# A change to a kernel

A Trainium2 kernel in raw Bass. Each change is traced through the code before it is run; then its result is given, and at the end why.

## The inputs

From the reference program:

~~~python
kernel_name = 'mk_conv_preact_d2_conv_nhwc1024_r4_2fc4df'
~~~

The reference program's inputs, by name, type and shape:

~~~text
x: float32 [4, 16, 16, 256]
L0_conv_w_in: float32 [8, 16]
L0_conv_w_qk: float32 [256, 128]
L0_conv_w_out: float32 [16, 8]
L0_conv_rel_bias: float32 [32, 8]
L1_conv_w_qkv: float32 [768, 256]
L1_conv_w_out: float32 [256, 256]
~~~

## The kernel

This version passes the check below. Parts that the changes do not touch are left out, as marked.

~~~python
import math
from contextlib import ExitStack
import numpy as np
import concourse.bass as bass
from concourse import mybir
F32 = mybir.dt.float32
F32R = mybir.dt.float32r
ALU = mybir.AluOpType
ACT = mybir.ActivationFunctionType
AX = mybir.AxisListType
P = 128
BATCH, HEIGHT, WIDTH, CH = 4, 16, 16, 256
TOK = HEIGHT * WIDTH
TT = TOK // P
CT = CH // P
HD = 16
HA = 8
HB = 16
CHUNK = 4 * WIDTH
NCH = TOK // CHUNK
GRP = 32
GC = CH // GRP
EPS = 1e-5
SCALE = HD ** -0.5
LOWEST = float(np.finfo(np.float32).min)
NBUCKET = 32
MAXDIST = 32
UNITS = 2 * BATCH
BLK = 8
BW = 512
TOEP = CH + P
NDIAG = 512
C_ID, C_GRP, C_SUB, C_HEAD, C_QUAD, C_HALF, C_PAIR, C_LOW = (0, P, 2 * P) + tuple(2 * P + HD + n for n in (0, 8, 12, 14, 18))
C_END = C_LOW + 1
# ... lines 35 to 46 left out
    half, exact = NBUCKET // 2, NBUCKET // 4
# ... lines 48 to 52 left out
def build(nc, x, w_in, w_qk, w_outa, rel_bias, w_qkv, w_outb, consts, buckets, out):
    with ExitStack() as ctx:
        def sb(name, shape, dt=F32):
            return ctx.enter_context(nc.sbuf_tensor(name, shape, dt))
        def sem(name):
            return ctx.enter_context(nc.semaphore(name))
        X = sb("X", [P, BATCH, TT, CH])
# ... lines 60 to 80 left out
        WinK = sb("WinK", [P, TT, P])
        WoutK = sb("WoutK", [P, TT, P])
        WQ = sb("WQ", [P, 2, P])
        WK = sb("WK", [P, 2, P])
        WT = sb("WT", [P, CT, 3 * CH])
        WoT = sb("WoT", [P, 2, CH])
        XR = sb("XR", [P, CH])
        QH = sb("QH", [P, 2, CH], F32R)
        Qst = sb("Qst", [P, 3, 2, CH], F32R)
        MRING = 11
        QM = sb("QM", [P, MRING, CH], F32R)
        KH = sb("KH", [P, 3, 2, CH], F32R)
        KL = sb("KL", [P, 3, 2, CH], F32R)
        VA = sb("VA", [P, 3, 2, HA, 32])
        XT = sb("XT", [P, CT, TOK])
# ... lines 96 to 105 left out
        KORDER = (0, 0, 1, 2, 3, 2, 1)
        WINDOW = (0, 1, 5, 3)
# ... lines 108 to 110 left out
        QRING = 3
        Qk = sb("Qk", [P, QRING, BW])
        VB = sb("VB", [P, 3, NCH, HB, 32])
        PT = sb("PT", [P, BLK, BW])
# ... lines 115 to 117 left out
        NM = sb("NM", [P, 2, 32])
        DRING = 3
        D = sb("D", [P, DRING, BW], F32R)
        OS = sb("OS", [P, 2, BW])
        RC = sb("RC", [P, 2, 16])
        ON = sb("ON", [P, 2, 2, P])
        OT = sb("OT", [P, 2, 2, P])
        Y = sb("Y", [P, 2, CH])
        bank = [ctx.enter_context(nc.psum_tensor(f"bank{n}", [P, BW], F32)) for n in range(8)]
        S_BANK, Z_BANK, O_BANK, F_BANK, G_BANK = 0, 2, 4, 6, 7
        rows = nc.dram_tensor("bias_rows", (HA, NDIAG), F32, kind="Internal").ap()
# ... lines 129 to 132 left out
        TPARTS = 4
# ... lines 134 to 161 left out
        def is_a(i):
            return i < BATCH
        def halves(i):
            return i + 1 if is_a(i) else BATCH + 2 * (i - BATCH + 1)
        def grouped(t, b):
            return t[:, b].rearrange("p t (g c) -> p t g c", c=GC)
        def spread(t, b):
            return t[:, b].unsqueeze(1).unsqueeze(3).to_broadcast([P, TT, GRP, GC])
        def v_total(i):
            return i + 1 if is_a(i) else BATCH + 2 * (i - BATCH + 1)
        AHEAD = 2
        GROUPS = [(0, 1), (1, 2), (2, BATCH)]
        SUM_BANK = [O_BANK + 1, O_BANK, O_BANK + 1]
        @block.sync
        def _(sp):
# ... lines 177 to 188 left out
            sp.dma_start(woutb, w_outb.rearrange("(a p) c -> p a c", p=P)).then_inc(woutb_in, 16)
            for i in range(BATCH, UNITS):
                for cp in range(2):
                    n = halves(i - 1) + cp + 1
# ... lines 193 to 197 left out
        def _(pool):
# ... lines 199 to 212 left out
            def center(g):
                pool.wait_ge(mu_ready, g)
                for b in range(*GROUPS[g]):
                    nc.gpsimd.tensor_tensor(grouped(Xc, b), grouped(X, b), spread(Mu, b), op=ALU.subtract).then_inc(cent_pool, 1)
            def scale(g, b):
                pool.wait_ge(rs_ready, g + 1)
                nc.gpsimd.tensor_tensor(grouped(Xn, b)[:, :, ::-1, ::-1], grouped(Xc, b), spread(Rs, b), op=ALU.mult).then_inc(xn_pool, 1)
            def diagonal(i, u):
                idx = i * BLK + u
                pool.wait_ge(max_ready, idx + 1)
                if idx >= DRING:
                    pool.wait_ge(z_done, idx - DRING + 1)
                nc.gpsimd.tensor_tensor(D[:, idx % DRING, 0:CH].rearrange("p (h q) -> p h q", h=2),
                                        con[:, C_ID:C_ID + P].unsqueeze(1).to_broadcast([P, 2, P]),
                                        NM[:, i % 2, 2 * u:2 * u + 2].unsqueeze(2).to_broadcast([P, 2, P]), op=ALU.mult).then_inc(da_ready, 1)
# ... lines 228 to 239 left out
            def scale_b(b):
                if b:
                    pool.wait_ge(xt_ready, b)
                pool.wait_ge(gve_ready, b + 1)
                nc.gpsimd.tensor_tensor(grs[:], gve[:], mhalf[:], op=ALU.pow).then_inc(grs_ready, 1)
# ... lines 245 to 258 left out
            center(2)
            for i in range(UNITS + 1):
                for u in range(BLK):
                    ahead = (i - 1) * BLK + u + AHEAD
                    if 0 <= ahead < BATCH * BLK:
                        diagonal(ahead // BLK, ahead % BLK)
                    if BATCH * BLK <= ahead < UNITS * BLK:
                        head_queries(ahead // BLK, ahead % BLK)
                    if i == 0 and u == BLK - 1:
                        scale(2, 2)
                    if i == 1 and u == 0:
                        scale(2, 3)
                    if BATCH <= i + 1 < UNITS and u == 3:
                        scale_b(i + 1 - BATCH)
                    if BATCH <= i < UNITS and u == 1:
                        window_values(i - BATCH)
        @block.tensor
        def _(pe):
# ... lines 277 to 286 left out
            def bias_rows():
                pe.wait_ge(rb_in, 16)
                pe.wait_ge(hot_in, 16)
                nc.tensor.matmul(bank[Z_BANK + 1][0:HA, :], rb[:], hot, start=True, stop=True).then_inc(diag_done, 1)
            def query_key_weights():
                pe.wait_ge(con_in, 16)
                pe.wait_ge(wqk_in, 16)
                for a in range(2):
                    last = nc.tensor.transpose(bank[S_BANK][:, a * P:(a + 1) * P], wqk[:, a, :], ident)
                last.then_inc(wqk_done, 1)
# ... lines 297 to 306 left out
            def moments(g, which, ready, done):
                b0, b1 = GROUPS[g]
                pe.wait_ge(ready, g + 1)
                if g == 2:
                    pe.wait_ge(rs_ready, 1)
                col = 256 * which
                for t in range(TT):
                    last = nc.tensor.matmul(bank[SUM_BANK[g]][:, col:col + (b1 - b0) * GRP], avg[:],
                                            Part[:, which, b0:b1, t, :], start=(t == 0), stop=(t == TT - 1))
                last.then_inc(done, 1)
            def wait_bank_f(i):
                if i > 0:
                    if is_a(i - 1):
                        pe.wait_ge(k_ready, i)
                    else:
                        pe.wait_ge(v_ready, v_total(i - 1))
            def project_a(i, step):
                f = bank[G_BANK if step % 2 else F_BANK]
                if step == 0:
                    if i == 0:
                        pe.wait_ge(xn_dve, 1)
                        pe.wait_ge(small_ready, 2)
                    else:
                        pe.wait_ge(xn_pool, i)
                    wait_bank_f(i)
                    for t in range(TT):
                        last = nc.tensor.matmul(f[:, 0:CH], WinK[:, t, :], Xn[:, i, t, :], start=(t == 0), stop=(t == TT - 1))
                    last.then_inc(xr_done, 1)
                if step == 1:
                    if i == 0:
                        pe.wait_ge(wqk_ready, 2)
                    else:
                        pe.wait_ge(v_ready, v_total(i - 1))
                    pe.wait_ge(xr_ready, i + 1)
                    for t in range(2):
                        last = nc.tensor.matmul(f[:, t * CH:(t + 1) * CH], WQ[:, t, :], XR[:, ::-1], start=True, stop=True)
                    last.then_inc(q_done, 1)
                if step == 2:
                    for t in range(2):
                        last = nc.tensor.matmul(f[:, t * CH:(t + 1) * CH], WK[:, t, :], XR[:], start=True, stop=True)
                    last.then_inc(k_done, 1)
                if step == 3:
                    pe.wait_ge(q_ready, i + 1)
                    for m in range(2):
                        for t in range(TT):
                            last = nc.tensor.matmul(f[:, m * P:(m + 1) * P], Xn[:, i, t, m * P:(m + 1) * P], WinK[:, t, :],
                                                    start=(t == 0), stop=(t == TT - 1))
                    last.then_inc(v_done, 1)
            def project_b(i, step):
                b = i - BATCH
                f, m = bank[F_BANK], bank[G_BANK]
                if step == 0:
                    pe.wait_ge(res_ready, b + 1)
                    wait_bank_f(i)
                    for k in range(CT):
                        for t in range(TT):
                            last = nc.tensor.transpose(f[:, k * TOK + t * P:k * TOK + (t + 1) * P],
                                                       X1[:, b, t, k * P:(k + 1) * P], ident)
                    last.then_inc(xt_done, 1)
                if step == 1:
                    pe.wait_ge(agg_ready, b + 1)
                    if b:
                        pe.wait_ge(kh_ready, i)
                    else:
                        pe.wait_ge(v_ready, v_total(i - 1))
                    nc.tensor.matmul(m[:, 0:CT], con[:, C_GRP:C_GRP + P], agg[:, :, 0], start=True, stop=True).then_inc(gm_done, 1)
                if step == 2:
                    pe.wait_ge(mom_ready, b + 1)
                    nc.tensor.matmul(m[:, 4:4 + CT], con[:, C_GRP:C_GRP + P], mom[:], start=True, stop=True).then_inc(gv_done, 1)
                if step in (3, 4):
                    if step == 3:
                        pe.wait_ge(xt_ready, b + 1)
                        pe.wait_ge(wb_ready, 4)
                    else:
                        f = m
                        pe.wait_ge(gve_ready, b + 1)
                    for g in range(2):
                        for k in range(CT):
                            col = (step - 3) * CH + g * P
                            last = nc.tensor.matmul(f[:, g * TOK:(g + 1) * TOK], WT[:, k, col:col + P], XT[:, k, :],
                                                    start=(k == 0), stop=(k == CT - 1))
                    last.then_inc(q_done if step == 3 else k_done, 1)
                if step == 5:
                    pe.wait_ge(qh_ready, i + 1)
                    for t in range(TT):
                        for k in range(CT):
                            last = nc.tensor.matmul(f[:, t * CH:(t + 1) * CH], XT[:, k, t * P:(t + 1) * P], WT[:, k, 2 * CH:],
                                                    start=(k == 0), stop=(k == CT - 1))
                    last.then_inc(v_done, 1)
# ... lines 396 to 413 left out
                                        start=True, stop=True)
            def shifted_a(i, u):
                z = bank[Z_BANK + u % 2]
                n, q = i % 3, u // 4
                zs = z[:].rearrange("p (s n) -> p s n", s=2)
                nc.tensor.matmul(z[:], minus[:], D[:, (i * BLK + u) % DRING, 0:CH].unsqueeze(1).to_broadcast([P, 2, CH]),
                                 start=True, stop=False, skip_group_check=True)
                for s in range(2):
                    for keys in (KH, KL):
                        last = nc.tensor.matmul(zs[:, s, :], keys[:, n, q, s * P:(s + 1) * P], QM[:, (i * BLK + u) % MRING, :],
                                                start=False, stop=(s == 1 and keys is KL), skip_group_check=True)
                return last
            def shifted_b(i, u):
                z = bank[Z_BANK + u % 2]
                b = i - BATCH
                c, g = u // 2, u % 2
                nc.tensor.matmul(z[:], minus[:], D[:, (i * BLK + u) % DRING, :], start=True, stop=False, skip_group_check=True)
                pe.wait_ge(qk_ready, b * BLK + u + 1)
                w = WINDOW[c] * CHUNK
                return nc.tensor.matmul(z[:], Kf[:, b % 3, g, w:w + 2 * CHUNK], Qk[:, (b * BLK + u) % QRING, :],
                                        start=False, stop=True, skip_group_check=True)
            def scores(i, u):
                idx = i * BLK + u
                if u == 0:
                    pe.wait_ge(q_ready, i + 1)
                    if is_a(i):
                        pe.wait_ge(k_ready, i + 1)
                if idx >= 2:
                    pe.wait_ge(max_ready, idx - 1)
                (scores_a if is_a(i) else scores_b)(i, u).then_inc(s_done, 1)
            def shifted(i, u):
                idx = i * BLK + u
                if is_a(i):
                    pe.wait_ge(da_ready, idx + 1)
                else:
                    pe.wait_ge(d_ready, idx - BATCH * BLK + 1)
                if not is_a(i) and u == 0:
                    pe.wait_ge(kh_ready, i + 1)
                if idx >= 2:
                    pe.wait_ge(p_ready, idx - 1)
                (shifted_a if is_a(i) else shifted_b)(i, u).then_inc(z_done, 1)
            def values(i, half):
                o = bank[O_BANK + half]
                pe.wait_ge(p_ready, i * BLK + 4 * (half + 1))
                if half == 0:
                    if is_a(i):
                        pe.wait_ge(v_ready, v_total(i))
                        if i == 0:
                            pe.wait_ge(fills, 1)
                    else:
                        pe.wait_ge(vx_ready, 3 * (i - BATCH + 1))
                    if i == 0:
                        pe.wait_ge(wb_ready, 4)
                        pe.wait_ge(rs_ready, 3)
                if i > 0:
                    if half == 0 or not is_a(i - 1):
                        pe.wait_ge(res_ready, halves(i - 1) - (0 if is_a(i - 1) else 1 - half))
                    else:
                        pe.wait_ge(ot_ready, halves(i - 1))
                if is_a(i):
                    for mt in range(2):
                        for hh in range(4):
                            last = nc.tensor.matmul(o[32 * hh:32 * hh + 32, 0:CH], VA[:, i % 3, mt, 4 * half + hh, :],
                                                    PT[:, 4 * half + hh, mt * CH:(mt + 1) * CH],
                                                    start=(mt == 0), stop=(mt == 1))
                else:
                    for j in range(4):
                        for c2 in range(2):
                            for hh in range(4):
                                h = 4 * j + hh
                                col = j * P + c2 * CHUNK
                                last = nc.tensor.matmul(o[32 * hh:32 * hh + 32, col:col + CHUNK],
                                                        VB[:, (i - BATCH) % 3, 2 * half + c2, h, :],
                                                        PT[:, 4 * half + 2 * c2 + j // 2, hh * P + j % 2 * CHUNK:hh * P + (j % 2 + 1) * CHUNK],
                                                        start=True, stop=True)
                last.then_inc(pv_done, 1)
            def finish(i, half, step):
                n = halves(i - 1) + (half if not is_a(i) else 0) if i else 0
                o = bank[O_BANK + half]
                if step == 0:
                    if is_a(i):
                        pe.wait_ge(os_ready, 2 * (i + 1))
                        for nt in range(2):
                            for q in range(2):
                                col = (2 * nt + q) * P
                                last = nc.tensor.transpose(o[:, col:col + P], OS[:, q, nt * P:(nt + 1) * P], ident)
                    else:
                        pe.wait_ge(os_ready, 2 * i + half + 1)
                        for j in range(4):
                            last = nc.tensor.transpose(o[:, j * P:(j + 1) * P], OS[:, half, j * P:(j + 1) * P], ident)
                    last.then_inc(t1_done, 1)
                if step == 1:
                    pe.wait_ge(on_ready, n + 1)
                    t2 = bank[O_BANK + 1] if is_a(i) else o
                    for k in range(2):
                        src = ON[:, k, 0, :] if is_a(i) else ON[:, half, k, :]
                        last = nc.tensor.transpose(t2[:, k * P:(k + 1) * P], src, ident)
                    last.then_inc(t2_done, 1)
                if step == 2:
                    pe.wait_ge(ot_ready, n + 1)
                    if is_a(i):
                        for t in range(TT):
                            last = nc.tensor.matmul(o[:, t * CH:(t + 1) * CH], WoutK[:, t, :],
                                                    OT[:, 0, :, :].rearrange("p a b -> p (a b)"), start=True, stop=True)
                    else:
                        for g in range(2):
                            last = nc.tensor.matmul(o[:, 0:CH], OT[:, half, g, :], WoT[:, g, :], start=(g == 0), stop=(g == 1))
                    last.then_inc(f_done, 1)
            def weights_b(n):
                if n == 0:
                    pe.wait_ge(wqkv_in, 16)
                    pe.wait_ge(rs_ready, 2)
                else:
                    pe.wait_ge(wb_ready, n)
                if n == 3:
                    pe.wait_ge(woutb_in, 16)
                for m in range(4):
                    if n < 3:
                        src = wqkv[:, 2 * n + m % 2, (m // 2) * P:(m // 2 + 1) * P]
                    else:
                        src = woutb[:, m % 2, (m // 2) * P:(m // 2 + 1) * P]
                    last = nc.tensor.transpose(bank[O_BANK][:, m * P:(m + 1) * P], src, ident)
                last.then_inc(wb_done, 1)
            pe.wait_ge(dve_fills, 1)
            moments(0, 0, part_ready, mean_done)
            bias_rows()
            query_key_weights()
            moments(0, 1, part2_ready, var_done)
            small_weights()
            moments(1, 0, part_ready, mean_done)
            project_a(0, 0)
            project_a(0, 1)
            project_a(0, 2)
            moments(1, 1, part2_ready, var_done)
            query_bias(0)
            query_bias(1)
            project_a(0, 3)
            pe.wait_ge(rounded, 1)
            for i in range(UNITS + 2):
                for u in range(BLK):
                    if i < UNITS:
                        scores(i, u)
                    if i == 0:
                        if u + 2 < HA:
                            query_bias(u + 2)
                        if u in (1, 3, 5, 7):
                            weights_b(u // 2)
                        if u == 0:
                            moments(2, 0, part_ready, mean_done)
                        if u == 5:
                            moments(2, 1, part2_ready, var_done)
                    if 0 < i <= UNITS:
                        shifted(i - 1, u)
                    if 1 < i <= UNITS + 1:
                        if is_a(i - 2):
                            if u == 1:
                                values(i - 2, 1)
                            if u in (2, 4, 5):
                                finish(i - 2, 0, (2, 4, 5).index(u))
                        else:
                            if u in (0, 1):
                                finish(i - 2, 0, u + 1)
                            if u == 0:
                                values(i - 2, 1)
                            if u in (2, 4, 5):
                                finish(i - 2, 1, (2, 4, 5).index(u))
                    if i + 1 < BATCH and u in (1, 3, 4, 6):
                        project_a(i + 1, (1, 3, 4, 6).index(u))
                    if BATCH <= i + 1 < UNITS and u in (0, 2, 4, 5, 6):
                        project_b(i + 1, (0, 2, 4, 5, 6).index(u) + 1)
                    if BATCH <= i + 2 < UNITS and u == 7:
                        project_b(i + 2, 0)
                    if 0 < i <= UNITS:
                        if u == 6:
                            values(i - 1, 0)
                        if not is_a(i - 1) and u == 7:
                            finish(i - 1, 0, 0)
        @block.vector
        def _(dve):
            V = nc.vector
            V.memset(avg[:], 1.0 / (TOK * GC)).then_inc(dve_fills, 1)
            V.memset(eps[:], EPS).then_inc(dve_fills, 1)
            def part_sums(g, src, which, done):
                b0, b1 = GROUPS[g]
                V.tensor_reduce(Part[:, which, b0:b1].rearrange("p b t g -> p (b t g)"),
                                src[:, b0:b1].rearrange("p b t (g c) -> p (b t g) c", c=GC), AX.X, ALU.add).then_inc(done, 1)
            def norm_x(g, step):
                b0, b1 = GROUPS[g]
                m = bank[SUM_BANK[g]]
                if step == 0:
                    for b in range(b0, b1):
                        dve.wait_ge(x_in[b], 16)
                    part_sums(g, X, 0, part_ready)
                if step == 1:
                    dve.wait_ge(mean_done, g + 1)
                    if g == 0:
                        mean = m[:, 0:GRP].unsqueeze(1).unsqueeze(3).to_broadcast([P, TT, GRP, GC])
                        V.tensor_tensor(grouped(Xc, 0), grouped(X, 0), mean, op=ALU.subtract).then_inc(cent_ready, 1)
                    else:
                        V.tensor_copy(Mu[:, b0:b1].rearrange("p b g -> p (b g)"), m[:, 0:(b1 - b0) * GRP]).then_inc(mu_ready, 1)
                if step == 2:
                    dve.wait_ge(sq_ready, b1)
                    part_sums(g, Sq, 1, part2_ready)
                if step == 3:
                    dve.wait_ge(sd_ready, g + 1)
                    V.reciprocal(Rs[:, b0:b1], Sd[:, b0:b1]).then_inc(rs_ready, 1)
                    if g == 0:
                        dve.wait_ge(rs_ready, 1)
                        V.tensor_tensor(grouped(Xn, 0)[:, :, ::-1, ::-1], grouped(Xc, 0), spread(Rs, 0), op=ALU.mult).then_inc(xn_dve, 1)
            def small_weights():
                dve.wait_ge(con_in, 16)
                dve.wait_ge(small_done, 1)
                sub = con[:, C_SUB:C_SUB + HD]
                small = bank[Z_BANK]
                V.tensor_tensor(WinK[:].rearrange("p t (h f) -> p (t h) f", f=HD),
                                small[:, 0:TT * HA].unsqueeze(2).to_broadcast([P, TT * HA, HD]),
                                sub.unsqueeze(1).to_broadcast([P, TT * HA, HD]), op=ALU.mult).then_inc(small_ready, 1)
                V.tensor_tensor(WoutK[:].rearrange("p t (c f) -> p (t c) f", f=WIDTH),
                                small[:, 64:64 + HEIGHT].unsqueeze(2).to_broadcast([P, HEIGHT, WIDTH]),
                                sub.unsqueeze(1).to_broadcast([P, HEIGHT, WIDTH]), op=ALU.mult).then_inc(small_ready, 1)
            def query_key_weights():
                dve.wait_ge(wqk_done, 1)
                for k, w in enumerate((WQ, WK)):
                    src = bank[S_BANK][:, 0:2 * P].rearrange("p (h k d) -> p h k d", k=2, d=HD)[:, :, k, :]
                    V.tensor_copy(w[:].rearrange("p t (h r d) -> p (t h) r d", r=2, d=HD),
                                  src.unsqueeze(2).to_broadcast([P, HA, 2, HD])).then_inc(wqk_ready, 1)
            def queries_keys(i, which):
                if is_a(i):
                    f = bank[G_BANK if which == 0 else F_BANK]
                    if which == 0:
                        if i >= 3:
                            dve.wait_ge(z_done, BLK * (i - 2))
                        dve.wait_ge(qh_ready, i + 1)
                        V.scalar_tensor_tensor(Qst[:, i % 3].rearrange("p t n -> p (t n)"),
                                               QH[:].rearrange("p t n -> p (t n)").bitcast(F32), con[:, C_LOW:C_LOW + 1], f[:],
                                               ALU.mult, ALU.add).then_inc(q_ready, 1)
                    else:
                        dve.wait_ge(kh_ready, i + 1)
                        V.tensor_tensor(KL[:, i % 3].rearrange("p t n -> p (t n)"), f[:],
                                        KH[:, i % 3].rearrange("p t n -> p (t n)").bitcast(F32), op=ALU.subtract).then_inc(k_ready, 1)
                else:
                    b = i - BATCH
                    if which == 0:
                        dve.wait_ge(qh_ready, i + 1)
                        if b >= 2:
                            dve.wait_ge(s_done, BLK * (i - 1))
                        for v in range(2):
                            last = V.tensor_scalar(Qs[:, b % 2, :, :, v, :], Qn[:, b % 3].rearrange("p g (c q) -> p g c q", c=NCH),
                                                   con[:, C_HALF + v:C_HALF + v + 1], None, ALU.mult)
                        last.then_inc(q_ready, 1)
            def head_keys(i, g):
                b = i - BATCH
                dve.wait_ge(kh_ready, i + 1)
                if b:
                    dve.wait_ge(s_done, BLK * (i - 1) + 7 + g)
                for a in range(4):
                    last = V.tensor_scalar(Km[:, g, a, :], Kf[:, b % 3, g, CHUNK:CHUNK + TOK],
                                           con[:, C_QUAD + a:C_QUAD + a + 1], None, ALU.mult)
                last.then_inc(km_ready, 1)
            def value_rows(i):
                f = bank[G_BANK if is_a(i) else F_BANK]
                dve.wait_ge(v_done, i + 1)
                if is_a(i):
                    if i >= 3:
                        dve.wait_ge(pv_done, 2 * (i - 2))
                    V.tensor_copy(VA[:, i % 3, :, :, 0:HD], f[:, 0:2 * P].rearrange("p (m h d) -> p m h d", m=2, d=HD)).then_inc(v_ready, 1)
                else:
                    b = i - BATCH
                    if b == 0:
                        dve.wait_ge(fills, 11)
                    if b >= 3:
                        dve.wait_ge(pv_done, 2 * (i - 2))
                        dve.wait_ge(vx_ready, 3 * (b - 2))
                    for t in range(TT):
                        V.tensor_copy(VB[:, b % 3, 2 * t + 1, :, 0:HD],
                                      f[:, t * CH:(t + 1) * CH].rearrange("p (h d) -> p h d", d=HD)).then_inc(v_ready, 1)
            def norm_b(b, step):
                m = bank[G_BANK]
                c0 = 4 * b
                if step == 0:
                    dve.wait_ge(xt_done, b + 1)
                    for k in range(CT):
                        V.bn_stats(bst[:, k, :], bank[F_BANK][:, k * TOK:(k + 1) * TOK]).then_inc(stat_step, 1)
                    dve.wait_ge(stat_step, c0 + 2)
                    if b:
                        dve.wait_ge(gm_done, b)
                    for k in range(CT):
                        last = V.bn_aggr(agg[:, k, :], bst[:, k, :])
                    last.then_inc(agg_ready, 1)
                if step == 1:
                    dve.wait_ge(gm_done, b + 1)
                    V.tensor_copy(gm[:], m[:, 0:CT]).then_inc(stat_step, 1)
                    dve.wait_ge(agg_ready, b + 1)
                    dve.wait_ge(stat_step, c0 + 3)
                    V.tensor_tensor(dev[:], agg[:, :, 0], gm[:], op=ALU.subtract).then_inc(stat_step, 1)
                    dve.wait_ge(stat_step, c0 + 4)
                    V.tensor_tensor(dsq[:], dev[:], dev[:], op=ALU.mult).then_inc(mom_step, 1)
                    dve.wait_ge(mom_step, b + 1)
                    V.tensor_tensor(mom[:], dsq[:], agg[:, :, 1], op=ALU.add).then_inc(mom_ready, 1)
                if step == 2:
                    dve.wait_ge(gv_done, b + 1)
                    V.tensor_scalar(gve[:], m[:, 4:4 + CT], EPS, None, ALU.add).then_inc(gve_ready, 1)
                if step == 3:
                    dve.wait_ge(grs_ready, b + 1)
                    V.scalar_tensor_tensor(gnb[:], gm[:], -1.0, grs[:], ALU.mult, ALU.mult).then_inc(gnb_ready, 1)
            def block_max(i, u):
                dve.wait_ge(s_done, i * BLK + u + 1)
                s = bank[S_BANK + u % 2]
                if i >= 2 and is_a(i - 2):
                    dve.wait_ge(da_ready, (i - 2) * BLK + u + 1)
                elif i >= 2:
                    dve.wait_ge(d_ready, (i - 2 - BATCH) * BLK + u + 1)
                if is_a(i):
                    if i == 0:
                        dve.wait_ge(tq_ready, u + 1)
                    for nt in range(2):
                        half = s[:, nt * CH:(nt + 1) * CH]
                        last = V.tensor_tensor_reduce(half, half, Tq[:, u, nt * P:nt * P + CH],
                                                      1.0, LOWEST, ALU.add, ALU.max, NM[:, i % 2, 2 * u + nt:2 * u + nt + 1])
                    last.then_inc(max_ready, 1)
                else:
                    V.tensor_reduce(NM[:, i % 2, 4 * u:4 * u + 4], s[:].rearrange("p (h m) -> p h m", h=4), AX.X, ALU.max).then_inc(max_ready, 1)
            def diagonal(i, u):
                idx = i * BLK + u
                n = 4
                dve.wait_ge(max_ready, idx + 1)
                dve.wait_ge(z_done, idx - DRING + 1)
                V.tensor_tensor(D[:, idx % DRING, 0:n * P].rearrange("p (h q) -> p h q", h=n),
                                con[:, C_ID:C_ID + P].unsqueeze(1).to_broadcast([P, n, P]),
                                NM[:, i % 2, n * u:n * u + n].unsqueeze(2).to_broadcast([P, n, P]), op=ALU.mult).then_inc(d_ready, 1)
            def biased(i, u):
                z = bank[Z_BANK + u % 2][:].rearrange("p (s n) -> p s n", s=2)
                dve.wait_ge(z_done, i * BLK + u + 1)
                strip = Tk[:, u, :]
                strip = bass.AP(strip.tensor, strip.offset, [strip.ap[0], [P, 2], [1, CH]])
                V.tensor_tensor(z, z, strip, op=ALU.add).then_inc(zb_ready, 1)
            def divide(i, half):
                n = (halves(i - 1) if i else 0) + (0 if is_a(i) else half)
                o = bank[O_BANK + half]
                dve.wait_ge(t1_done, n + 1)
                V.reciprocal(RC[:, half, :], o[:].rearrange("p (a z) -> p a z", z=32)[:, :, HD]).then_inc(rc_ready, 1)
                dve.wait_ge(rc_ready, n + 1)
                if is_a(i):
                    V.tensor_tensor(ON[:, :, 0, :].rearrange("p n (h d) -> p n h d", d=HD),
                                    o[:].rearrange("p (n h z) -> p n h z", n=2, z=32)[:, :, :, 0:HD],
                                    RC[:, half, :].rearrange("p (n h) -> p n h", n=2).unsqueeze(3).to_broadcast([P, 2, HA, HD]),
                                    op=ALU.mult).then_inc(on_ready, 1)
                else:
                    V.tensor_tensor(ON[:, half].rearrange("p g (h d) -> p (g h) d", d=HD),
                                    o[:].rearrange("p (h z) -> p h z", z=32)[:, :, 0:HD],
                                    RC[:, half, :].unsqueeze(2).to_broadcast([P, HB, HD]), op=ALU.mult).then_inc(on_ready, 1)
            def residual(i, half):
                n = (halves(i - 1) if i else 0) + (0 if is_a(i) else half)
                o = bank[O_BANK + half]
                dve.wait_ge(f_done, n + 1)
                if is_a(i):
                    V.tensor_tensor(X1[:, i].rearrange("p t c -> p (t c)"), o[:], X[:, i].rearrange("p t c -> p (t c)"),
                                    op=ALU.add).then_inc(res_ready, 1)
                else:
                    b = i - BATCH
                    if b:
                        dve.wait_ge(y_out[half], 16 * b)
                    V.tensor_tensor(Y[:, half], o[:, 0:CH], X1[:, b, half, :], op=ALU.add).then_inc(res_ready, 1)
            norm_x(0, 0)
            norm_x(0, 1)
            dve.wait_ge(diag_done, 1)
            V.tensor_copy(diag, bank[Z_BANK + 1][0:HA, :]).then_inc(diag_ready, 1)
            norm_x(0, 2)
            norm_x(1, 0)
            query_key_weights()
            norm_x(0, 3)
            small_weights()
            norm_x(1, 1)
            V.tensor_scalar(minus[:], con[:, C_ID:C_ID + P], 0.0, -1.0, ALU.mult, ALU.add).then_inc(rounded, 1)
            norm_x(1, 2)
            queries_keys(0, 0)
            queries_keys(0, 1)
            norm_x(1, 3)
            norm_x(2, 0)
            value_rows(0)
            for i in range(UNITS + 2):
                for u in range(BLK):
                    ahead = (i - 1) * BLK + u + AHEAD
                    if BATCH * BLK <= ahead < UNITS * BLK:
                        diagonal(ahead // BLK, ahead % BLK)
                    if i < UNITS:
                        block_max(i, u)
                    if 0 < i <= BATCH:
                        biased(i - 1, u)
                    if i == 0:
                        if u == 0:
                            norm_x(2, 1)
                        if u == 4:
                            norm_x(2, 2)
                        if u == 6:
                            norm_x(2, 3)
                    if 1 < i <= UNITS + 1:
                        if u == 1 and not is_a(i - 2):
                            residual(i - 2, 0)
                        if u == 2:
                            divide(i - 2, 0 if is_a(i - 2) else 1)
                        if u == 5:
                            residual(i - 2, 0 if is_a(i - 2) else 1)
                    if i + 1 < BATCH:
                        if u == 3:
                            queries_keys(i + 1, 0)
                        if u == 5:
                            queries_keys(i + 1, 1)
                        if u == 6:
                            value_rows(i + 1)
                    if BATCH <= i + 1 < UNITS:
                        if u in (0, 2, 3):
                            norm_b(i + 1 - BATCH, (0, 2, 3).index(u) + 1)
                        if u == 4:
                            queries_keys(i + 1, 0)
                        if u == 6:
                            head_keys(i + 1, 0)
                            value_rows(i + 1)
                        if u == 7:
                            head_keys(i + 1, 1)
                    if BATCH <= i + 2 < UNITS and u == 7:
                        norm_b(i + 2 - BATCH, 0)
                    if 0 < i <= UNITS and not is_a(i - 1) and u == 7:
                        divide(i - 1, 0)
        @block.scalar
        def _(act):
            A = nc.scalar
            act.dma_start(con[:], consts).then_inc(con_in, 16)
            act.dma_start(win[:], w_in).then_inc(win_in, 16)
            act.dma_start(wouta[:], w_outa).then_inc(wouta_in, 16)
            act.dma_start(wqk[:], w_qk.rearrange("(a p) c -> p a c", p=P)).then_inc(wqk_in, 16)
            act.wait_ge(dve_fills, 2)
            A.activation(warm[:, 0:1], eps[:], ACT.Sqrt)
            def squares(b):
                if b == 0:
                    act.wait_ge(cent_ready, 1)
                else:
                    act.wait_ge(cent_pool, b)
                A.activation(Sq[:, b], Xc[:, b], ACT.Square).then_inc(sq_ready, 1)
            def deviation(g):
                b0, b1 = GROUPS[g]
                act.wait_ge(var_done, g + 1)
                A.activation(Sd[:, b0:b1].rearrange("p b g -> p (b g)"), bank[SUM_BANK[g]][:, 256:256 + (b1 - b0) * GRP],
                             ACT.Sqrt, bias=eps[:]).then_inc(sd_ready, 1)
            def weights_b(n):
                act.wait_ge(wb_done, n + 1)
                src = bank[O_BANK][:].rearrange("p (k r) -> p k r", k=2)
                dst = WT[:, :, n * CH:(n + 1) * CH] if n < 3 else WoT[:]
                A.activation(dst, src, ACT.Copy).then_inc(wb_ready, 1)
            def projected(i, which):
                f = bank[G_BANK if which == (1 if is_a(i) else 2) else F_BANK]
                if is_a(i):
                    if which == 0:
                        act.wait_ge(xr_done, i + 1)
                        if i:
                            act.wait_ge(k_done, i)
                        A.activation(XR[:], f[:, 0:CH], ACT.Copy).then_inc(xr_ready, 1)
                    if which == 1:
                        act.wait_ge(q_done, i + 1)
                        if i:
                            act.wait_ge(q_ready, i)
                        A.activation(QH[:].rearrange("p t n -> p (t n)"), f[:], ACT.Copy).then_inc(qh_ready, 1)
                    if which == 2:
                        act.wait_ge(k_done, i + 1)
                        if i >= 3:
                            act.wait_ge(z_done, BLK * (i - 2))
                        A.activation(KH[:, i % 3].rearrange("p t n -> p (t n)"), f[:], ACT.Copy).then_inc(kh_ready, 1)
                else:
                    b = i - BATCH
                    if which == 0:
                        act.wait_ge(gnb_ready, b + 1)
                        for k in range(CT):
                            last = A.activation(XT[:, k, :], f[:, k * TOK:(k + 1) * TOK], ACT.Identity,
                                                bias=gnb[:, k:k + 1], scale=grs[:, k:k + 1])
                        last.then_inc(xt_ready, 1)
                    if which == 1:
                        act.wait_ge(q_done, i + 1)
                        if b >= 3:
                            act.wait_ge(qk_ready, BLK * (b - 2))
                        A.activation(Qn[:, b % 3].rearrange("p g n -> p (g n)"), f[:], ACT.Copy).then_inc(qh_ready, 1)
                    if which == 2:
                        act.wait_ge(k_done, i + 1)
                        if b >= 3:
                            act.wait_ge(z_done, BLK * (i - 2))
                        src = f[:].rearrange("p (g n) -> p g n", g=2)
                        for slot, c, m in ((0, 0, 1), (1, 0, 4), (5, 2, 1), (6, 1, 1)):
                            last = A.activation(Kf[:, b % 3, :, slot * CHUNK:(slot + m) * CHUNK],
                                                src[:, :, c * CHUNK:(c + m) * CHUNK], ACT.Copy)
                        last.then_inc(kh_ready, 1)
            def head_queries(i, u):
                idx = i * BLK + u
                if u == 0:
                    act.wait_ge(q_ready, i + 1)
                if idx >= MRING:
                    act.wait_ge(z_done, idx - MRING + 1)
                A.activation(QM[:, idx % MRING, :], Qst[:, i % 3, u // 4, :].bitcast(F32), ACT.Copy,
                             scale=con[:, C_PAIR + u % 4:C_PAIR + u % 4 + 1]).then_inc(qm_ready, 1)
            def probabilities(i, u):
                if is_a(i):
                    act.wait_ge(zb_ready, i * BLK + u + 1)
                else:
                    act.wait_ge(z_done, i * BLK + u + 1)
                if i >= 1 and u % 4 == 0:
                    act.wait_ge(pv_done, 2 * (i - 1) + u // 4 + 1)
                A.activation(PT[:, u, :], bank[Z_BANK + u % 2][:], ACT.Exp, scale=SCALE).then_inc(p_ready, 1)
            def unnormalised(i, half):
                act.wait_ge(pv_done, 2 * i + half + 1)
                if i:
                    act.wait_ge(t1_done, halves(i - 1) - (0 if is_a(i - 1) else 1 - half))
                w = CH if is_a(i) else BW
                A.activation(OS[:, half, 0:w], bank[O_BANK + half][:, 0:w], ACT.Copy).then_inc(os_ready, 1)
            def normalised(i, half):
                n = (halves(i - 1) if i else 0) + (0 if is_a(i) else half)
                t2 = bank[O_BANK + 1] if is_a(i) else bank[O_BANK + half]
                act.wait_ge(t2_done, n + 1)
                if i:
                    act.wait_ge(f_done, halves(i - 1) - (0 if is_a(i - 1) else 1 - half))
                A.activation(OT[:, 0 if is_a(i) else half].rearrange("p a b -> p (a b)"), t2[:, 0:2 * P], ACT.Copy).then_inc(ot_ready, 1)
            def query_bias(h):
                act.wait_ge(tq_done, h + 1)
                A.activation(Tq[:, h, :], bank[Z_BANK + h % 2][:, 0:TOEP], ACT.Copy).then_inc(tq_ready, 1)
            squares(0)
            deviation(0)
            projected(0, 0)
            squares(1)
            projected(0, 1)
            head_queries(0, 0)
            projected(0, 2)
            head_queries(0, 1)
            deviation(1)
            query_bias(0)
            query_bias(1)
            for i in range(UNITS + 2):
                for u in range(BLK):
                    if i == 0:
                        if u + 2 < HA:
                            query_bias(u + 2)
                        if u in (1, 3, 5, 7):
                            weights_b(u // 2)
                        if u == 2:
                            squares(2)
                            squares(3)
                        if u == 5:
                            deviation(2)
                            A.activation(warm[:, 1:2], eps[:], ACT.Exp)
                    if 0 < i <= UNITS:
                        probabilities(i - 1, u)
                    ahead = i * BLK + u + AHEAD
                    if ahead < BATCH * BLK:
                        head_queries(ahead // BLK, ahead % BLK)
                    if 1 < i <= UNITS + 1:
                        if u == 0 and not is_a(i - 2):
                            normalised(i - 2, 0)
                            unnormalised(i - 2, 1)
                        if u == 1 and is_a(i - 2):
                            unnormalised(i - 2, 1)
                        if u == 4:
                            normalised(i - 2, 0 if is_a(i - 2) else 1)
                    if i + 1 < BATCH and u in (1, 3, 4):
                        projected(i + 1, (1, 3, 4).index(u))
                    if BATCH <= i + 1 < UNITS and u in (3, 4, 5):
                        projected(i + 1, u - 3)
                    if 0 < i <= UNITS and u == 6:
                        unnormalised(i - 1, 0)
def kernel(x, L0_conv_w_in, L0_conv_w_qk, L0_conv_w_out, L0_conv_rel_bias, L1_conv_w_qkv, L1_conv_w_out):
    import concourse.bacc as bacc
    from concourse.bass_utils import run_bass_kernel_spmd
    nc = bacc.Bacc("TRN2", target_bir_lowering=False, num_devices=1)
    consts, buckets = shape_constants()
    given = {
        "x": np.ascontiguousarray(x).reshape(BATCH, TOK, CH), "w_in": L0_conv_w_in, "w_qk": L0_conv_w_qk,
        "w_outa": L0_conv_w_out, "rel_bias": L0_conv_rel_bias, "w_qkv": L1_conv_w_qkv, "w_outb": L1_conv_w_out,
        "consts": consts, "buckets": buckets,
    }
    arrays = {name: np.ascontiguousarray(a) for name, a in given.items()}
    aps = {name: nc.dram_tensor(name, a.shape, mybir.dt.from_np(a.dtype), kind="ExternalInput").ap() for name, a in arrays.items()}
    out = nc.dram_tensor("y", (BATCH, TOK, CH), F32, kind="ExternalOutput").ap()
    build(nc, out=out, **aps)
    r = run_bass_kernel_spmd(nc, [arrays], core_ids=[0])
    return r.results[0]["y"].reshape(BATCH, HEIGHT, WIDTH, CH)
~~~

## The check

Each version is built for the chip and then run in the instruction-level simulator with its race detector on. The run must end, and the outputs must be finite and agree with the reference within bounds. A version can fail by a data race, a semaphore race, a deadlock, NaN or inf, wrong values, a read of memory that it has not written, or a refusal by the build. The simulator fills memory that was never written with NaN and refuses most reads of bytes that still belong to an earlier tile.

## Change 1, to the kernel above

~~~diff
--- before.py
+++ after.py
@@ -466,7 +466,7 @@
                         pe.wait_ge(wb_ready, 4)
                         pe.wait_ge(rs_ready, 3)
                 if i > 0:
-                    if half == 0 or not is_a(i - 1):
+                    if half == 1 or not is_a(i - 1):
                         pe.wait_ge(res_ready, halves(i - 1) - (0 if is_a(i - 1) else 1 - half))
                     else:
                         pe.wait_ge(ot_ready, halves(i - 1))
@@ -504,7 +504,7 @@
                     last.then_inc(t1_done, 1)
                 if step == 1:
                     pe.wait_ge(on_ready, n + 1)
-                    t2 = bank[O_BANK + 1] if is_a(i) else o
+                    t2 = o
                     for k in range(2):
                         src = ON[:, k, 0, :] if is_a(i) else ON[:, half, k, :]
                         last = nc.tensor.transpose(t2[:, k * P:(k + 1) * P], src, ident)
@@ -513,7 +513,7 @@
                     pe.wait_ge(ot_ready, n + 1)
                     if is_a(i):
                         for t in range(TT):
-                            last = nc.tensor.matmul(o[:, t * CH:(t + 1) * CH], WoutK[:, t, :],
+                            last = nc.tensor.matmul(bank[O_BANK + 1][:, t * CH:(t + 1) * CH], WoutK[:, t, :],
                                                     OT[:, 0, :, :].rearrange("p a b -> p (a b)"), start=True, stop=True)
                     else:
                         for g in range(2):
@@ -560,7 +560,7 @@
                             weights_b(u // 2)
                         if u == 0:
                             moments(2, 0, part_ready, mean_done)
-                        if u == 5:
+                        if u == 6:
                             moments(2, 1, part2_ready, var_done)
                     if 0 < i <= UNITS:
                         shifted(i - 1, u)
@@ -568,8 +568,8 @@
                         if is_a(i - 2):
                             if u == 1:
                                 values(i - 2, 1)
-                            if u in (2, 4, 5):
-                                finish(i - 2, 0, (2, 4, 5).index(u))
+                            if u in (3, 5, 6):
+                                finish(i - 2, 0, (3, 5, 6).index(u))
                         else:
                             if u in (0, 1):
                                 finish(i - 2, 0, u + 1)
@@ -579,10 +579,8 @@
                                 finish(i - 2, 1, (2, 4, 5).index(u))
                     if i + 1 < BATCH and u in (1, 3, 4, 6):
                         project_a(i + 1, (1, 3, 4, 6).index(u))
-                    if BATCH <= i + 1 < UNITS and u in (0, 2, 4, 5, 6):
-                        project_b(i + 1, (0, 2, 4, 5, 6).index(u) + 1)
-                    if BATCH <= i + 2 < UNITS and u == 7:
-                        project_b(i + 2, 0)
+                    if BATCH <= i + 1 < UNITS and u in (0, 1, 2, 5, 6, 7):
+                        project_b(i + 1, (0, 1, 2, 5, 6, 7).index(u))
                     if 0 < i <= UNITS:
                         if u == 6:
                             values(i - 1, 0)
@@ -764,7 +762,7 @@
                                     RC[:, half, :].unsqueeze(2).to_broadcast([P, HB, HD]), op=ALU.mult).then_inc(on_ready, 1)
             def residual(i, half):
                 n = (halves(i - 1) if i else 0) + (0 if is_a(i) else half)
-                o = bank[O_BANK + half]
+                o = bank[O_BANK + 1] if is_a(i) else bank[O_BANK + half]
                 dve.wait_ge(f_done, n + 1)
                 if is_a(i):
                     V.tensor_tensor(X1[:, i].rearrange("p t c -> p (t c)"), o[:], X[:, i].rearrange("p t c -> p (t c)"),
@@ -796,43 +794,42 @@
                     ahead = (i - 1) * BLK + u + AHEAD
                     if BATCH * BLK <= ahead < UNITS * BLK:
                         diagonal(ahead // BLK, ahead % BLK)
+                    if BATCH <= i < UNITS and u == 0:
+                        head_keys(i, 1)
                     if i < UNITS:
                         block_max(i, u)
+                    if BATCH <= i < UNITS and u == 0:
+                        value_rows(i)
                     if 0 < i <= BATCH:
                         biased(i - 1, u)
                     if i == 0:
                         if u == 0:
                             norm_x(2, 1)
-                        if u == 4:
+                        if u == 5:
                             norm_x(2, 2)
-                        if u == 6:
+                        if u == 7:
                             norm_x(2, 3)
                     if 1 < i <= UNITS + 1:
                         if u == 1 and not is_a(i - 2):
                             residual(i - 2, 0)
-                        if u == 2:
+                        if u == (3 if is_a(i - 2) else 2):
                             divide(i - 2, 0 if is_a(i - 2) else 1)
-                        if u == 5:
+                        if u == (7 if is_a(i - 2) else 5):
                             residual(i - 2, 0 if is_a(i - 2) else 1)
                     if i + 1 < BATCH:
-                        if u == 3:
+                        if u == 4:
                             queries_keys(i + 1, 0)
                         if u == 5:
                             queries_keys(i + 1, 1)
-                        if u == 6:
+                        if u == 7:
                             value_rows(i + 1)
                     if BATCH <= i + 1 < UNITS:
-                        if u in (0, 2, 3):
-                            norm_b(i + 1 - BATCH, (0, 2, 3).index(u) + 1)
-                        if u == 4:
+                        if u in (0, 1, 2, 3):
+                            norm_b(i + 1 - BATCH, u)
+                        if u == 6:
                             queries_keys(i + 1, 0)
-                        if u == 6:
+                        if u == 7:
                             head_keys(i + 1, 0)
-                            value_rows(i + 1)
-                        if u == 7:
-                            head_keys(i + 1, 1)
-                    if BATCH <= i + 2 < UNITS and u == 7:
-                        norm_b(i + 2 - BATCH, 0)
                     if 0 < i <= UNITS and not is_a(i - 1) and u == 7:
                         divide(i - 1, 0)
         @block.scalar
@@ -924,7 +921,7 @@
                 A.activation(OS[:, half, 0:w], bank[O_BANK + half][:, 0:w], ACT.Copy).then_inc(os_ready, 1)
             def normalised(i, half):
                 n = (halves(i - 1) if i else 0) + (0 if is_a(i) else half)
-                t2 = bank[O_BANK + 1] if is_a(i) else bank[O_BANK + half]
+                t2 = bank[O_BANK + half]
                 act.wait_ge(t2_done, n + 1)
                 if i:
                     act.wait_ge(f_done, halves(i - 1) - (0 if is_a(i - 1) else 1 - half))
@@ -953,7 +950,7 @@
                         if u == 2:
                             squares(2)
                             squares(3)
-                        if u == 5:
+                        if u == 6:
                             deviation(2)
                             A.activation(warm[:, 1:2], eps[:], ACT.Exp)
                     if 0 < i <= UNITS:
@@ -965,14 +962,14 @@
                         if u == 0 and not is_a(i - 2):
                             normalised(i - 2, 0)
                             unnormalised(i - 2, 1)
-                        if u == 1 and is_a(i - 2):
+                        if u == 2 and is_a(i - 2):
                             unnormalised(i - 2, 1)
-                        if u == 4:
+                        if u == (5 if is_a(i - 2) else 4):
                             normalised(i - 2, 0 if is_a(i - 2) else 1)
                     if i + 1 < BATCH and u in (1, 3, 4):
                         projected(i + 1, (1, 3, 4).index(u))
-                    if BATCH <= i + 1 < UNITS and u in (3, 4, 5):
-                        projected(i + 1, u - 3)
+                    if BATCH <= i + 1 < UNITS and u in (4, 5, 6):
+                        projected(i + 1, u - 4)
                     if 0 < i <= UNITS and u == 6:
                         unnormalised(i - 1, 0)
 def kernel(x, L0_conv_w_in, L0_conv_w_qk, L0_conv_w_out, L0_conv_rel_bias, L1_conv_w_qkv, L1_conv_w_out):
~~~

### Trace

1. The hunks, in diff order.
 - PE `values`: the bank guard swaps. For an A predecessor, half 1 now waits `res_ready` and half 0 waits `ot_ready`.
 - PE `finish` step 1: A's `t2` moves from bank 5 to bank 4. Step 2: A's output moves from bank 4 to bank 5.
 - PE loop: `moments(2, 1)` moves u 5→6. A finishes move to u 3, 5, 6. `project_b` steps 0..5 run at u 0, 1, 2, 5, 6, 7, with step 0 one outer trip later.
 - DVE `residual`: A reads bank 5.
 - DVE loop: `head_keys(i,1)` and `value_rows(i)` move to u=0 of the next trip. `norm_x(2,2/3)` move to u 5 and 7, A divide to 3, A residual to 7. A queries and values move to 4 and 7, `norm_b` to 0..3, B queries to 6, `head_keys(.,0)` to 7.
 - ACT: `normalised` reads A's `t2` from bank 4. `deviation(2)` moves to u=6, A `unnormalised(.,1)` to 2, A `normalised` to 5, B `projected` to 4, 5, 6.

2. Bank 4 for A block i. `values(i,0)` writes it and `unnormalised(i,0)` reads it. Step 0 waits `os_ready, 2 * (i + 1)`, then transposes into it. `divide` reads it after `t1_done`. Does the new `t2 = o` overwrite it during the divide? Step 1 waits `on_ready, n + 1`, which the final multiply raises, so both DVE reads are finished. `normalised` then reads bank 4 and raises `ot_ready`. `values(i+1,0)` waits `ot_ready, halves(i)`. For i=3 the successor is B block 4, half 0: `not is_a(3)` is false, so it waits `ot_ready >= 4`. The last reader of bank 4 is covered.

3. Bank 5 for A. `values(i,1)` writes it and ACT copies it out. Is that copy finished before step 2 writes the bank? `os_ready` 2(i+1) counts both halves and step 0 waited for it. `residual` reads bank 5 after `f_done`. `values(i+1,1)` waits `res_ready >= i+1`; for B block 4 this is 4 − 0 = 4. For block 5, `halves(4)=6` gives 5 for half 0 and 6 for half 1. Both guards match the new owners.

4. OS, ON and OT reuse. OS half 0 is rewritten at ACT u=6 after `t1_done >= i`, now produced at PE u=3 of the same trip, which is earlier. ON is rewritten after a `t1_done` that PE raises after the previous step 1 transposes; the Trainium skill's TensorE page has matmuls complete in program order. OT waits `f_done`. At trip 5, u=7, DVE runs `residual(3)` and then `divide(4,0)`: `t1_done >= 5` comes from PE's u=7 finish, after its u=6 step 2. No gap.

5. Can the later A residual close a wait cycle? In trip 3, PE u=1 `values(1,1)` waits `res_ready >= 1`. DVE supplies it at trip 2, u=7, from `f_done >= 1` at PE u=6. That needs `ot_ready` from ACT u=5, `t2_done` from PE u=5, `on_ready` from DVE u=3, `t1_done` from PE u=3, `os_ready` from ACT u=2 and `pv_done` from PE u=1. Each supplier precedes its consumer. ACT `probabilities(2,4)` needs `pv_done >= 4`, given by `values(1,1)` at PE u=1. No cycle.

6. Trip 0 moments. DVE u=5 `norm_x(2,2)` waits `sq_ready >= 3+1`, supplied by ACT u=2 after Pool's `center(2)`. PE u=6 then writes bank 5 column 256, and ACT u=6 reads it. DVE u=7 raises `rs_ready` to 3. Could PE meet the DVE mean read in bank 5? `norm_x(2,1)` is on DVE before the `part2_ready` that PE waits for, and Pool centres from its `Mu` result. `values(0,0)` waits `rs_ready, 3`, so bank 5 is free before `values(0,1)`. Pool `scale(2,2)` at u=7 and `project_a(2,0)` at trip 1, u=1 only wait for this. Closed.

7. A projections. For block 1, PE writes F at u=1, G at u=3, F at u=4 and G at u=6. Step 3 waits `q_ready >= 2` from DVE u=4. Value rows move to u=7; the next G writer, step 1 at trip 1, u=3, waits `v_ready >= 2`. ACT's block-1 `head_queries` starts at u=6, after DVE u=4; its printed ACT wait is `q_ready, i + 1`. Block 3's `value_rows` at trip 2 needs `pv_done >= 2`, and PE issued `values(0,1)` at u=1. Closed.

8. B step 0. Block 4, trip 3, u=0: `res_ready >= 1` comes from trip 2, u=7, and `k_ready >= 4` from trip 2, u=5. Block 5, trip 4, u=0 waits `v_ready >= v_total(4) = 6`, and `value_rows(4)` is now at DVE trip 4, u=0. Does DVE get there? It passes `head_keys(4,1)` (kh_ready 5, ACT trip 3, u=6) and `block_max(4,0)`. The latter needs `s_done >= 33`, and PE issues `scores(4,0)` before step 0. `value_rows(4)` needs `v_done >= 5`, from PE trip 3, u=7. The order works. Block 7 at trip 6 needs `res_ready >= 4`, from trip 5, u=7.

9. B middle steps. DVE u=0 raises agg. PE u=1 waits agg plus `v_ready` 4 or `kh_ready >= i`, then writes G. DVE u=1 copies gm and makes mom; PE u=2 makes gv; DVE u=2 makes gve. Pool u=3 makes grs, after waiting `xt_ready, b` and `gve_ready`. DVE u=3 makes gnb, ACT u=4 writes XT, PE u=5 writes q into F after `xt_ready`. PE u=6 writes G after `gve_ready`, PE u=7 writes F after `qh_ready`. Is XT rewritten while the previous step 5 reads it? gnb follows `gv_done`, which follows that step on PE. Is F overwritten before value rows are read? Step 0 waits both rows. `stat_step` still rises by four per block, matching `c0 = 4 * b`.

10. Moved B consumers. Queries at u=6 wait `qh_ready` from ACT u=5; at block 6, `s_done >= 40` is long met. `head_keys(i,0)` at u=7 waits `s_done >= 8(i-1)+7`, scores(i-1,6). `head_keys(i,1)` at next u=0 waits 8i, the previous trip's last score, and precedes `block_max(i,0)`. scores_b is left out, so its exact `km_ready` wait is not visible. Both halves are produced before DVE waits for the new block's first score, so a wait for either count can be met. PE's order gives no new writer.

11. Pool's `window_values(i-4)` at trip i, u=1, is left out. Its inputs, chunks 1 and 3 of VB, arrive at DVE trip i, u=0, earlier than that program point. Does a late Pool starve PE? u=3's queries are issued at Pool u=1 before `window_values`, so DVE's u=0 row is reached without it. Block 7 rows wait `pv_done >= 10`, `values(4,1)` at PE trip 6, u=0, and `vx_ready >= 3`. Closed on the printed lines.

12. ACT ends. At trip 5 (A predecessor 3), u=5 has `normalised(3)` then `projected(6,1)`; PE u=5 issues the t2 transposes and then step 3, whose `xt_ready` comes from ACT u=4. PE u=6 step 2 gets `ot_ready`. ACT u=6 `projected(.,2)` needs k from PE u=6 before `values(i-1,0)`, then `unnormalised` follows. The last trips have no `project_b`: trip 7 still runs `head_keys(7,1)` and `value_rows(7)`, so block 7 is complete.

13. No fault was found. The riskiest new access is A's step 2 write into bank 5, closed before it by `os_ready, 2 * (i + 1)` and after it by `res_ready` in `values` half 1. The remaining doubt is in the left-out `scores_b`, `head_queries` and `window_values` waits. Forecast: the version passes.

Verdict before the run: it passes the check (chance of passing: 88 in 100).

### Result

The version passed the check.

## Why change 1 passed

A near version deadlocked:

~~~text
DeadlockException: Deadlock detected!
simulate(): machine quiescent with 17 timeline(s) still parked — deadlock:
  Core 0: PE waits for DVE, DVE waits for PE.
  Core 0: PE is stuck at I-901 (Matmult, kernel.py:363): v_ready (Sem154) is 4 and must be >= 6. DVE I-1975 (TensorCopy, kernel.py:686) would add 1, but comes 6 instructions after I-1967, where DVE is stuck; 7 more instructions would add to it.
  Core 0: DVE is stuck at I-1967 (BNStats, kernel.py:694): xt_done (Sem156) is 1 and must be >= 2. PE I-904 (Matmult, kernel.py:363) would add 1, but comes 3 instructions after I-901,
~~~

From that version to this one:

~~~diff
--- before.py
+++ after.py
@@ -799,4 +799,6 @@
                     if i < UNITS:
                         block_max(i, u)
+                    if BATCH <= i < UNITS and u == 0:
+                        value_rows(i)
                     if 0 < i <= BATCH:
                         biased(i - 1, u)
@@ -829,6 +831,4 @@
                         if u == 7:
                             head_keys(i + 1, 0)
-                    if BATCH <= i < UNITS and u == 0:
-                        value_rows(i)
                     if 0 < i <= UNITS and not is_a(i - 1) and u == 7:
                         divide(i - 1, 0)
~~~

The tightest place is PSUM bank 6 (F) at the start of outer trips 4 to 6. PE runs `project_b(i + 1, 0)` at u=0, and `wait_bank_f` holds it on `v_ready, v_total(i - 1)` until the previous block's value rows have left the bank. For block 5, in trip 4, that is `v_ready >= 6`: four A blocks plus two rows of block 4.

DVE must therefore reach `value_rows(4)` before it waits for what that PE step produces. In this version `value_rows(i)` follows `block_max(i, 0)` and precedes `norm_b(i + 1 - BATCH, 0)`, whose first wait is on `xt_done`. For block 4, `value_rows` waits `v_done >= 5`, met by PE at trip 3, u=7, and `fills, 11`, whose suppliers are not in the printed lines.

The near version put `value_rows(i)` after the `norm_b` calls of the same u. Its message shows the cycle: PE I-901 has `v_ready` 4 and needs 6, while DVE is stuck at the BNStats I-1967 with `xt_done` 1, needing 2. The TensorCopy I-1975 that would add to `v_ready` stands behind it, and the Matmult I-904 that would raise `xt_done` stands behind I-901. The deciding rule comes from the code: each engine's block meets its waits in program order, so the supplier of a wait must not stand behind a wait for something that the waiter issues only behind its own wait.

The trace in hindsight. Step 8 decided it: it recounts `v_total(4) = 6` and places `value_rows(4)` at DVE trip 4, u=0, after `block_max`. It checks the waits in front of that call, but does not name `norm_b(1, 0)` behind it as the call that must stay later. Step 9 has one false statement: "Pool u=3 makes grs, after waiting `xt_ready, b`" is right for b above 0, but the code has `if b:`, so block 4 has no such wait. Step 10 makes the same slip: the `s_done` waits of `head_keys` also stand under `if b:`, so block 4 has none. Steps 10 and 11 rest partly on left-out lines of `scores_b` and `window_values`; the pass settles in the simulator the doubt about their waits. It settles nothing about the chip, which was not run.

To carry over. When a producer's step moves to the same loop position as the drain of the bank it reuses, check on the draining engine that the drain stands before the first wait on that step's output.
